# A change to a kernel

A Trainium2 kernel in raw Bass. Each change is traced through the code before it is run; then its result is given, and at the end why.

## The inputs

The reference program's inputs, by name, type and shape:

~~~text
L0_attn_x: float32 [16, 256, 128]
L0_attn_qkv_w: float32 [128, 384]
L0_attn_qkv_b: float32 [384]
L0_attn_out_w: float32 [128, 128]
L0_attn_out_b: float32 [128]
L0_attn_g_attn: float32 [128]
L0_attn_b_attn: float32 [128]
L0_attn_g1: float32 [128]
L0_attn_b1: float32 [128]
L0_attn_g2: float32 [128]
L0_attn_b2: float32 [128]
L0_attn_w_ctx: float32 [128, 128]
L0_attn_w_x: float32 [128, 128]
L0_attn_b_inl: float32 [128]
L0_attn_ff_w1: float32 [128, 512]
L0_attn_ff_b1: float32 [512]
L0_attn_ff_w2: float32 [512, 128]
L0_attn_ff_b2: float32 [128]
L0_ffn_up: float32 [8, 256, 128]
L0_ffn_gate: float32 [8, 256, 128]
L0_ffn_down: float32 [8, 128, 256]
L0_ffn_router: float32 [8, 128]
L0_ffn_w_up_s: float32 [256, 128]
L0_ffn_w_gate_s: float32 [256, 128]
L0_ffn_w_down_s: float32 [128, 256]
L0_c: float32 [16, 128]
L0_wmod: float32 [128, 768]
L1_attn_Wp: float32 [128, 40]
L1_attn_bp: float32 [40]
L1_attn_Wv: float32 [128, 128]
L1_attn_Wo: float32 [128, 128]
L1_ffn_router_w: float32 [128, 8]
L1_ffn_up_w: float32 [7, 128, 512]
L1_ffn_gate_w: float32 [7, 128, 512]
L1_ffn_down_w: float32 [7, 512, 128]
L1_ffn_shared_up_w: float32 [128, 512]
L1_ffn_shared_gate_w: float32 [128, 512]
L1_ffn_shared_down_w: float32 [512, 128]
L1_c: float32 [16, 128]
L1_wmod: float32 [128, 768]
~~~

## The kernel

This version passes the check below. Parts that the changes do not touch are left out, as marked.

~~~python
import concourse.bass as bass
from concourse import mybir
from contextlib import ExitStack
FP32 = mybir.dt.float32
BF16 = mybir.dt.bfloat16
ALU = mybir.AluOpType
ACT = mybir.ActivationFunctionType
AX_X = mybir.AxisListType.X
P = 128
BATCH, SEQ, D = 16, 256, 128
TOK = BATCH * SEQ
CH = 512
NCH = TOK // CH
BPC = CH // SEQ
HEADS0, HD0 = 16, 8
HEADS1, HD1, DEPTH = 8, 16, 5
LEAVES = 2 ** DEPTH
FF = 512
STEPS, DT = 8, 0.1
EPS = 1e-5
E0, HID0 = 8, 256
E1, HID1, R1 = 7, 512, 8
ALPHA = 2.0
TILES = TOK // P
SLOTS = TILES + 7
ROW = D + 2
RING, OUTS = 12, 8
SQ = P // 32
def adaln_kernel(nc, a):
    ctx = ExitStack()
    with ctx:
        def sb(name, shape, dt=FP32):
            return ctx.enter_context(nc.sbuf_tensor(name, shape, dt))
        def sem(name):
            return ctx.enter_context(nc.semaphore(name))
        X = sb("X", [P, TOK])
        H = sb("H", [P, TILES * ROW])
        N = sb("N", [P, TOK])
        ATT = sb("ATT", [P, TOK])
        XS = sb("XS", [P, TOK])
        V = N
# ... lines 42 to 50 left out
        before = sb("before", [P, P])
# ... lines 52 to 81 left out
        VAW = 2 * HEADS0 * 32 + 32
# ... lines 83 to 113 left out
        def table(x, n):
            return x[:, n * 256:(n + 1) * 256].rearrange("p (t e) -> p t e", e=8)
# ... lines 116 to 129 left out
        sorted_rows = [nc.dram_tensor(f"sorted_rows{l}", (SLOTS * P, ROW), FP32) for l in range(2)]
        token_rows = [nc.dram_tensor(f"token_rows{l}", (TOK + SLOTS * P, D), FP32) for l in range(2)]
        PS = ctx.enter_context(nc.psum_tensor("PS", [P, 8, CH], FP32))
        C_QB, C_KB, C_OUTB, C_GA, C_BA, C_G1, C_B1, C_G2, C_B2, C_INL, C_FB2 = range(11)
        def col(n):
            return cols[:, n:n + 1]
# ... lines 136 to 150 left out
        RS = [{n: sem(f"r{l}_{n}") for n in (
            "xt", "logits", "s_gate", "onehot", "counts", "step", "pos",
            "dispatched", "s_up", "s_silu", "s_hidden", "s_sum", "s_x",
            "back", "x")} for l in range(2)]
        slot_sems = {n: sem("r_" + n) for n in ("xt_even", "xt_odd", "eid", "xk", "xf", "gate", "up", "wgate", "wup", "silu", "hidden", "down", "y")}
# ... lines 156 to 163 left out
        LN_AT = (0, 1, 2, 3), (4, 5)
        LN_AT3 = (0, 1, 2), (4, 5)
        LN_AT_U = (6, 7, 4), (5,)
        AHEAD = 4
        XT = (3, 7)
        A_PST, A_PSO, A_PSM = 3, 6, 7
        A_UNITS = 8 * BATCH
        A_LAG = 11
        A_STEPS = 8 * (BATCH + 2)
        F_H, F_Y = 6, 7
        def u_bank(q):
            return 4 + (q % 4 if q < 4 * STEPS else q % 2)
        NORM_STEPS = {8 * (b + 3) + 2 if b < BATCH - 2 else 8 * (b + 2) + 6: b for b in range(BATCH)}
        OUT_STEPS = {8 * (b + 3) + 7 if b < BATCH - 3 else 8 * (b + 3) + 3 if b < BATCH - 2 else 8 * (b + 2) + 7: b
                     for b in range(BATCH)}
        SPREAD_STEPS = {8 * (b + 2) + (6 if b < BATCH - 2 else 5): b for b in range(BATCH)}
        INVERT_STEPS = {8 * (b + 3) if b < BATCH - 2 else 8 * (b + 2) + 5: b for b in range(BATCH)}
        RESIDUAL_STEPS = {8 * (b + 4) + 2 if b < BATCH - 3 else 8 * (b + 3) + (5 if b < BATCH - 2 else 1): b
                          for b in range(BATCH - 1)}
        B_PSO, B_PSX = 6, 7
        ZV = HEADS1 * DEPTH + D
        LN_EXP = "natural_log_exp_and_others"
        LN_MODA0, LN_ATTN, LN_G1, LN_G2, LN_MODB0, LN_MODA1, LN_MODB1 = range(7)
        LNO = 4
        LD_A, LD_M0 = (7 + HEADS0) * 16, 11 * 16
        LD_L1 = (4 + HEADS1) * 16
        MOE = [dict(l=0, E=E0, NH=HID0 // P, HID=HID0, up=up0, gate=gate0, down=down0, rw=rw0, cap=E0 - 1, ln=LN_MODB0),
               dict(l=1, E=E1, NH=HID1 // P, HID=HID1, up=up1, gate=gate1, down=down1, rw=rw1, cap=E1 - 1, ln=LN_MODB1)]
        LOADS = [(SLOTS - r + RING - 1) // RING for r in range(RING)]
        def of_slot(l, k):
            return 16 * (l * LOADS[k % RING] + k // RING + 1)
        @block.sync
        def _(sp):
            def tokens(k):
                s = slice(k * CH, (k + 1) * CH)
                sp.dma_start(X[:, s], a["xT"][:, s]).then_inc(chunk_in[k], 16)
# ... lines 200 to 239 left out
            def tiles(l):
                q = RS[l]
                sp.wait_ge(q["dispatched"], 16 * TILES)
                for k in range(SLOTS):
                    r = k % RING
                    if k >= RING:
                        sp.wait_ge(q["xk"], l * SLOTS + k - RING + 1)
                        sp.wait_ge(q["y"], l * SLOTS + k - RING + 1)
                        sp.wait_ge(q["sent"][r], of_slot(l, k - RING))
                    sp.dma_start(slot_in[:, r, :], sorted_rows[l][k * P:(k + 1) * P, :]).then_inc(q["load"][r], 16)
            def returned(l):
                q = RS[l]
                sp.wait_ge(q["s_x"], NCH)
                for r in range(RING):
                    sp.wait_ge(q["sent"][r], 16 * (l + 1) * LOADS[r])
                for n in range(NCH):
                    sp.dma_start(N[:, n * CH:(n + 1) * CH].rearrange("p (n d) -> p n d", d=D),
                                 token_rows[l][n * CH:(n + 1) * CH, :].rearrange("(n p) d -> p n d", p=P)
                                 ).then_inc(chunk_in[n], 16)
# ... lines 259 to 268 left out
        def _(pe):
            def ln(call, src, ready=None, between=None, at=LN_AT, first=0, last=NCH):
                def centre(k):
                    if ready:
                        ready(k)
                    pe.wait_ge(ln_xn, 8 * call + k + 5 - len(at[0]))
                    nc.tensor.matmul(PS[:, at[0][k % len(at[0])], :], center[:, :], src[:, k * CH:(k + 1) * CH],
                                     start=True, stop=True).then_inc(ln_cen, 1)
# ... lines 277 to 288 left out
            def modulation(l):
                pe.wait_ge(ld_c[l], 32)
                pe.wait_ge(mod_silu, 1)
                for m in range(6):
                    c = (l * 6 + m) * BATCH
                    last = nc.tensor.matmul(PS[:, 7, c:c + BATCH], wmod[:, l, m * D:(m + 1) * D], sc[:, l, :],
                                            start=True, stop=True)
                last.then_inc(mod_ps, 1)
# ... lines 297 to 300 left out
            def idle(n, bank, width=CH):
                for _ in range(n):
                    nc.tensor.matmul(PS[:, bank, 0:width], center[:, :], wmod[:, 0, 0:width], start=True, stop=True)
            def project_qk(b):
                if b:
                    pe.wait_ge(a_va, b)
                pe.wait_ge(ln_out, LNO + 9 + b // BPC)
                x = N[:, b * SEQ:(b + 1) * SEQ]
                nc.tensor.matmul(PS[:, A_PSM, 0:SEQ], wqkv[:, 0:D], x, start=True, stop=True)
                nc.tensor.matmul(PS[:, A_PSM, SEQ:2 * SEQ], wqkv[:, D:2 * D], x, start=True, stop=True).then_inc(a_qkps, 1)
            def first_batch(k):
                if k == 4:
                    pe.wait_ge(ld_a, LD_A)
                    project_qk(0)
            ln(LN_ATTN, H, lambda k: pe.wait_ge(ln_out, LNO + k + 1), first_batch)
            def project_v(b):
                if b:
                    pe.wait_ge(a_m, b)
                else:
                    pe.wait_ge(a_k, 1)
                for n in range(2):
                    m = nc.tensor.matmul(PS[:, A_PSM, n * D:(n + 1) * D], N[:, b * SEQ + n * P:b * SEQ + (n + 1) * P],
                                         wqkv[:, 2 * D:3 * D], start=True, stop=True)
                m.then_inc(a_vps, 1)
            def transpose_maxima(b):
                pe.wait_ge(a_sp, b + 1)
                if b >= 3:
                    pe.wait_ge(a_att, b - 2)
                else:
                    pe.wait_ge(a_k, b + 2)
                for n, block in enumerate((0, 1, 1)):
                    m = nc.tensor.matmul(PS[:, A_PSM, n * P:(n + 1) * P], mxs[:, block, :], identb[:, :],
                                         start=True, stop=True)
                m.then_inc(a_mt, 1)
# ... lines 335 to 361 left out
            def minus_maxima(v):
                b, g, pair = v // 8, v % 8 // 2, (2 * (v % 2), 2 * (v % 2) + 1)
                if v == 0:
                    pe.wait_ge(mod_step, 11)
                    pe.wait_ge(ln_xn, 8 * LN_ATTN + 12)
                if v % 8 == 0:
                    pe.wait_ge(a_m, b + 1)
                if v:
                    pe.wait_ge(a_p, 2 * v - 1)
                for n, j in enumerate(pair):
                    r = slice(32 * j, 32 * j + 32)
                    nc.tensor.matmul(PS[:, A_PST + (2 * v + n) % 3, 0:3 * P], selb[r, g, :], mrow[r, b % 2, :], start=True, stop=True)
# ... lines 374 to 458 left out
            def widen(j):
                t = j // 4
                if j % 4 == 0:
                    pe.wait_ge(ln_out, LNO + 8 * LN_G2 + t + 1)
                if j:
                    pe.wait_ge(f_g, j + 4)
                else:
                    pe.wait_ge(ln_xn, 8 * LN_G2 + 8)
                nc.tensor.matmul(PS[:, F_H, :], w1[:, j % 4 * P:(j % 4 + 1) * P], N[:, t * CH:(t + 1) * CH],
                                 start=True, stop=True).then_inc(f_h, 1)
            def narrow(j):
                if j % 4 == 0:
                    pe.wait_ge(f_hy, j // 4 + 2)
                pe.wait_ge(f_g, j + 5)
                m = nc.tensor.matmul(PS[:, F_Y, :], w2[:, j % 4, :], sqb[:, j % 4, :], start=(j % 4 == 0), stop=(j % 4 == 3),
                                     skip_group_check=True)
                if j % 4 == 3:
                    m.then_inc(f_y, 1)
# ... lines 477 to 498 left out
            def moe(c):
                E, NH, HID, l = c["E"], c["NH"], c["HID"], c["l"]
                up, gate, down, q = c["up"], c["gate"], c["down"], RS[c["l"]]
                down_f = (down[:, :, :, :] if l == 0 else down).rearrange("p e j d -> p (e j d)")
# ... lines 503 to 518 left out
                def shared_in(j):
                    x = N[:, j // NH * CH:(j // NH + 1) * CH]
                    h = slice(j % NH * P, (j % NH + 1) * P)
                    pe.wait_ge(q["s_silu"], j + 1)
                    nc.tensor.matmul(PS[:, j % 2, :], gate[:, E, h], x, start=True, stop=True).then_inc(q["s_gate"], 1)
                    pe.wait_ge(q["s_hidden"], j + 1)
                    nc.tensor.matmul(PS[:, 2 + j % 2, :], up[:, E, h], x, start=True, stop=True).then_inc(q["s_up"], 1)
                def shared_out(j):
                    t, hb = j // NH, j % NH
                    pe.wait_ge(q["s_hidden"], j + 3)
                    if hb == 0 and t >= 2:
                        pe.wait_ge(q["s_x"], t - 1)
                    m = nc.tensor.matmul(PS[:, 4 + t % 2, :], down[:, E, hb, :], rsb[:, j % 2, :],
                                         start=(hb == 0), stop=(hb == NH - 1))
                    if hb == NH - 1:
                        m.then_inc(q["s_sum"], 1)
                shared_in(0)
# ... lines 536 to 541 left out
                nc.tensor.matmul(PS[:, 6, 0:256], beforeb[:, :], oh, start=True, stop=True).then_inc(q["counts"], 1)
                for j in range(1, NCH * NH):
                    shared_in(j)
                    if l == 0 and j == 1:
                        idle(3, 5)
                    shared_out(j - 1)
                shared_out(NCH * NH - 1)
                def first_column(k):
                    return pe.value_load(eid[0:1, k:k + 1], min_val=0, max_val=c["cap"] * HID)
                def turn(k):
                    r = k % RING
                    pe.wait_ge(q["load"][r], of_slot(l, k))
                    if k:
                        pe.wait_ge(q["xf"], l * SLOTS + k)
                    nc.tensor.transpose(PS[:, 7, 0:P], slot_in[:, r, 0:D], ident[:, :]).then_inc(q["xk"], 1)
                def gate_up(k):
# ... lines 558 to 560 left out
                    if k >= 2:
                        pe.wait_ge(q["silu"], l * SLOTS + k - 1)
                    for n in range(NH):
                        m = nc.tensor.matmul(PS[:, b, n * P:(n + 1) * P], wgate[:, b, n * P:(n + 1) * P], xnb[:, b, 0:P],
                                             start=True, stop=True)
                    m.then_inc(q["gate"], 1)
                    pe.wait_ge(q["wup"], l * SLOTS + k + 1)
                    if k >= 2:
                        pe.wait_ge(q["hidden"], l * SLOTS + k - 1)
                    for n in range(NH):
                        m = nc.tensor.matmul(PS[:, 2 + b, n * P:(n + 1) * P], wup[:, b, n * P:(n + 1) * P], xnb[:, b, 0:P],
                                             start=True, stop=True)
                    m.then_inc(q["up"], 1)
                def sum_down(k, e):
                    b = k % 2
                    pe.wait_ge(q["hidden"], l * SLOTS + k + 1)
                    if k:
                        pe.wait_ge(q["y"], l * SLOTS + k)
                    for n in range(NH):
                        m = nc.tensor.matmul(PS[:, 6, 0:D], rsb[:, b, n * P:(n + 1) * P],
                                             down_f[:, bass.ds(e + n * D, D)], start=(n == 0), stop=(n == NH - 1))
                    m.then_inc(q["down"], 1)
                pe.wait_ge(q["eid"], l + 1)
# ... lines 584 to 596 left out
            def turn_back(l, k):
                q = RS[l]
                pe.wait_ge(chunk_in[k], 16 * l + 32)
                if k >= 2:
                    pe.wait_ge(q["x"], k - 1)
                for n in range(4):
                    m = nc.tensor.transpose(PS[:, 6 + k % 2, n * P:(n + 1) * P], N[:, k * CH + n * P:k * CH + (n + 1) * P],
                                            ident[:, :])
                m.then_inc(q["back"], 1)
            pe.wait_ge(ld_m0, LD_M0)
            def ffn_done(k):
                pe.wait_ge(f_x, (1, NCH - 1)[k] if k < 2 else NCH)
            moe(dict(MOE[0], ready_pe=ffn_done))
            def residual_ready(k):
                pe.wait_ge(RS[0]["x"], k + 1)
                if k + AHEAD < NCH:
                    turn_back(0, k + AHEAD)
# ... lines 614 to 619 left out
            def project_zv(b):
                pe.wait_ge(ln_out, LNO + 8 * LN_MODA1 + b // BPC + 1)
                if b:
                    pe.wait_ge(b_va, b)
                else:
                    pe.wait_ge(ln_lv, 8 * LN_MODA1 + 9)
                for n in range(2):
                    last = nc.tensor.matmul(PS[:, 4, n * ZV:(n + 1) * ZV], N[:, b * SEQ + n * P:b * SEQ + (n + 1) * P], wpv[:, :],
                                            start=True, stop=True)
                last.then_inc(b_zv, 1)
            def transpose_leaves(b):
                pe.wait_ge(b_lv, b + 1)
                if b:
                    pe.wait_ge(b_lw, b)
                for g in range(2):
                    for n in range(2):
                        h = n * HEADS1 + 4 * g
                        last = nc.tensor.transpose(PS[:, 5, g * SEQ + n * P:g * SEQ + (n + 1) * P],
                                                   levels[DEPTH][:, h:h + 4, :].rearrange("p h l -> p (h l)"), ident[:, :])
                last.then_inc(b_lt, 1)
            def prefix_sums(b):
                pe.wait_ge(b_lf, b + 1)
                nc.tensor.matmul(PS[:, 5, :], prefix[:, :], lf[:, b % 2, :, :].rearrange("p g t -> p (g t)"),
                                 start=True, stop=True).then_inc(b_w, 1)
# ... lines 644 to 673 left out
            def out_project1(b):
                pe.wait_ge(b_on, b + 1)
                if b:
                    pe.wait_ge(b_x, b)
                for g in range(2):
                    last = nc.tensor.matmul(PS[:, B_PSX, 0:SEQ], wo1[:, g, :], ao1[:, g * SEQ:(g + 1) * SEQ],
                                            start=(g == 0), stop=(g == 1))
                last.then_inc(b_pj, 1)
# ... lines 682 to 711 left out
        def _(act):
# ... lines 713 to 720 left out
                def square(k):
                    act.wait_ge(ln_cen, 8 * call + k + 1)
                    nc.scalar.activation(sqb[:, k % 4, :], PS[:, at[0][k % len(at[0])], :], ACT.Square).then_inc(ln_sq, 1)
# ... lines 724 to 739 left out
            def take_qk(b):
                act.wait_ge(a_qkps, b + 1)
                if b >= 2:
                    act.wait_ge(a_q, 4 * (b - 1))
                if b >= 3:
                    act.wait_ge(a_t, 8 * (b - 2))
                nc.scalar.activation(qs[:, b % 2, :], PS[:, A_PSM, 0:SEQ], ACT.Identity, bias=col(C_QB))
                nc.scalar.activation(kf[:, b % 3, :], PS[:, A_PSM, SEQ:2 * SEQ], ACT.Identity, bias=col(C_KB)).then_inc(a_k, 1)
            ln(LN_ATTN, lambda k: take_qk(0) if k == 5 else None)
            act.wait_ge(ld_a, LD_A)
            def copy_maxima(b):
                act.wait_ge(a_mt, b + 1)
                if b >= 2:
                    act.wait_ge(a_t, 8 * (b - 1))
                nc.scalar.activation(mrow[:, b % 2, :], PS[:, A_PSM, 0:3 * P], ACT.Copy).then_inc(a_m, 1)
            def exps(v):
                w, j = v // 2, 2 * (v % 2)
                act.wait_ge(a_t, v + 1)
                if w >= 2:
                    act.wait_ge(a_av, w - 1)
                for n in range(2):
                    nc.scalar.activation(pw[:, w % 2, j + n, :], PS[:, A_PST + (2 * v + n) % 3, 0:3 * P],
                                         ACT.Exp).then_inc(a_p, 1)
            def keep_weighed(b):
                act.wait_ge(a_av, 4 * b + 4)
                if b:
                    act.wait_ge(a_on, b)
                nc.scalar.activation(av[:, :], PS[:, A_PSO, :], ACT.Copy).then_inc(a_cp, 1)
            def invert_sums(b):
                act.wait_ge(a_sh, b + 1)
                nc.scalar.activation(rec[:, :], rec[:, :], ACT.Ln).then_inc(a_ln, 1)
                act.wait_ge(a_ln, b + 1)
                nc.scalar.activation(rec[:, :], rec[:, :], ACT.Exp, scale=-1.0).then_inc(a_rec, 1)
            def add_bias(b):
                act.wait_ge(a_pj, b + 1)
                nc.scalar.activation(ATT[:, b * SEQ:(b + 1) * SEQ], PS[:, A_PSM, SEQ:2 * SEQ], ACT.Identity,
                                     bias=col(C_OUTB)).then_inc(a_att, 1)
# ... lines 777 to 791 left out
            def bend(q):
                act.wait_ge(i_p, q + 1)
                if 4 <= q < 4 * STEPS:
                    act.wait_ge(i_v, q - 3)
                elif q >= 4 * STEPS + 2:
                    act.wait_ge(i_v, q - 1)
                elif q == 4 * STEPS:
                    act.wait_ge(ln_xn, 8 * LN_G2 + 7)
                nc.scalar.activation(PS[:, u_bank(q), :], PS[:, q % 4, :], ACT.Tanh, bias=col(C_INL)).then_inc(i_u, 1)
            def gelu(j, bank):
                act.wait_ge(f_h, j + 1)
                if j % 4 == 0:
                    act.wait_ge(f_y, j // 4 + 1)
                nc.scalar.activation(sqb[:, j % 4, :], PS[:, bank, :], ACT.Gelu, bias=b1c[:, j % 4:j % 4 + 1]).then_inc(f_g, 1)
# ... lines 806 to 819 left out
            def moe(c):
                NH, HID, l, q = c["NH"], c["HID"], c["l"], RS[c["l"]]
                def keep_rows(k):
                    act.wait_ge(q["xt"], k + 1)
                    nc.scalar.activation(rows[l][:, 4 * k:4 * k + 4, 0:D], PS[:, XT[1], :].rearrange("p (n d) -> p n d", d=D),
                                         ACT.Copy).then_inc(q["xt_odd"], 1)
# ... lines 826 to 828 left out
                if l:
                    act.wait_ge(q["step"], 2)
                    nc.scalar.activation(expl, less, ACT.Exp).then_inc(r_exp, 1)
                for j in range(NCH * NH):
                    act.wait_ge(q["s_gate"], j + 1)
                    act.wait_ge(q["s_hidden"], j + 1)
                    nc.scalar.activation(sqb[:, j % 2, :], PS[:, j % 2, :], ACT.Silu).then_inc(q["s_silu"], 1)
                def silu(k):
                    b = k % 2
                    act.wait_ge(q["gate"], l * SLOTS + k + 1)
                    if k >= 2:
                        act.wait_ge(q["hidden"], l * SLOTS + k - 1)
                    nc.scalar.activation(sqb[:, b, 0:HID], PS[:, b, 0:HID], ACT.Silu).then_inc(q["silu"], 1)
                def weight(k):
                    r = k % RING
                    act.wait_ge(q["down"], l * SLOTS + k + 1)
                    if k >= OUTS:
                        act.wait_ge(q["sent"][(k - OUTS) % RING], of_slot(l, k - OUTS))
                    nc.scalar.activation(slot_out[:, k % OUTS, :], PS[:, 6, 0:D], ACT.Copy,
                                         scale=slot_in[:, r, D + 1:D + 2]).then_inc(q["y"], 1)
                gate_f = c["gate"].rearrange("p e h -> p (e h)")
                def first_column(k):
                    return act.value_load(eid[0:1, k:k + 1], min_val=0, max_val=c["cap"] * HID)
                def fetch_gate(k, e):
                    nc.scalar.activation(wgate[:, k % 2, 0:HID], gate_f[:, bass.ds(e, HID)], ACT.Copy).then_inc(q["wgate"], 1)
# ... lines 854 to 870 left out
            def exp_z(b):
                act.wait_ge(b_z, b + 1)
                nc.scalar.activation(ez[:, :], zb[:, :], ACT.Exp, scale=-1.0).then_inc(b_ez, 1)
            def copy_sums(b):
                act.wait_ge(b_w, b + 1)
                nc.scalar.activation(lw[:, b % 2, :, :].rearrange("p g t -> p (g t)"), PS[:, 5, :], ACT.Copy).then_inc(b_lw, 1)
            def exps_wave(w):
                for i in range(2):
                    act.wait_ge(b_s, 2 * w + i + 1)
                    nc.scalar.activation(pw[:, w % 2, 2 * i:2 * i + 2, :], PS[:, 2 * i:2 * i + 2, 0:3 * P], ACT.Exp,
                                         scale=1.0 / DEPTH).then_inc(b_p, 1)
            def keep_weighed1(b):
                act.wait_ge(b_av, 2 * b + 2)
                if b >= 2:
                    act.wait_ge(b_on, b - 1)
                nc.scalar.activation(av1[:, b % 2, :], PS[:, B_PSO, :], ACT.Copy).then_inc(b_cp, 1)
            def invert_sums1(b):
                act.wait_ge(b_sh, b + 1)
                nc.scalar.activation(rec1[:, b % 2, :], rec1[:, b % 2, :], ACT.Ln).then_inc(b_ln, 1)
                act.wait_ge(b_ln, b + 1)
                nc.scalar.activation(rec1[:, b % 2, :], rec1[:, b % 2, :], ACT.Exp, scale=-1.0).then_inc(b_rec, 1)
# ... lines 892 to 910 left out
        def _(dve):
# ... lines 912 to 915 left out
            for l in range(2):
                nc.vector.sem_inc(RS[l]["s_hidden"], 2)
            nc.vector.sem_inc(credit, 1)
            def modulate(l):
# ... lines 920 to 939 left out
                def settle_chunk(k):
                    dve.wait_ge(ln_xn, 8 * call + k + 5)
                    if scale.shape[1] == 1:
                        m = nc.vector.tensor_scalar(dst[:, k * CH:(k + 1) * CH], xnb[:, k % 4, :], scale, shift,
                                                    ALU.mult, ALU.add)
                    else:
                        for b in range(BPC):
                            n = k * BPC + b
                            m = nc.vector.tensor_scalar(dst[:, n * SEQ:(n + 1) * SEQ], xnb[:, k % 4, b * SEQ:(b + 1) * SEQ],
                                                        scale[:, n:n + 1], shift[:, n:n + 1], ALU.mult, ALU.add)
                    m.then_inc(ln_out, 1)
# ... lines 951 to 971 left out
            def maxima(t):
                g = t % 8 // 2
                for n in range(2):
                    if n and t % 8 == 0 and t:
                        last_part(t // 8 - 1)
                    dve.wait_ge(a_s, 2 * t + n + 1)
                    j, x = 2 * (t % 2) + n, PS[:, (2 * t + n) % 3, :]
                    nc.vector.tensor_tensor_reduce(x[:, 0:SEQ], x[:, 0:SEQ], above[:, :], 1.0, -3e38, ALU.add, ALU.max,
                                                   mx[:, t // 8 % 2, 1, j, g:g + 1])
                    nc.vector.tensor_tensor_reduce(x[:, SEQ:SEQ + P], x[:, SEQ:SEQ + P], above[:, P:SEQ], 1.0, -3e38,
                                                   ALU.add, ALU.max, mx[:, t // 8 % 2, 0, j, g:g + 1]).then_inc(a_mx, 1)
            parts = mxs[:, :, :].rearrange("p n (j g s) -> p n j g s", j=4, s=HD0)
            def split_maxima(b):
                dve.wait_ge(a_mx, 16 * b + 16)
                if b:
                    dve.wait_ge(a_mt, b)
                nc.vector.tensor_copy(parts[:, :, :, :, 0], mx[:, b % 2, :, :, :]).then_inc(a_st, 1)
                dve.wait_ge(a_st, 3 * b + 1)
                nc.vector.tensor_tensor(mxr[:, :, :, :], mx[:, b % 2, :, :, :], parts[:, :, :, :, 0], ALU.subtract).then_inc(a_st, 1)
                nc.vector.tensor_tensor(parts[:, :, :, :, 1], mx[:, b % 2, :, :, :], parts[:, :, :, :, 0],
                                        ALU.subtract).then_inc(a_st, 1)
            def last_part(b):
                dve.wait_ge(a_st, 3 * b + 3)
                nc.vector.tensor_tensor(parts[:, :, :, :, 2], mxr[:, :, :, :], parts[:, :, :, :, 1],
                                        ALU.subtract).then_inc(a_sp, 1)
            def values(b):
                o = b % 3 * VAW
                dve.wait_ge(a_vps, b + 1)
                if b >= 3:
                    dve.wait_ge(a_av, 4 * (b - 2))
                nc.vector.tensor_tensor(region[:, o:o + 2 * HEADS0 * 32].rearrange("p (k c) -> p k c", c=32)[:, :, 16:24],
                                        PS[:, A_PSM, 0:2 * D].rearrange("p (k d) -> p k d", d=HD0),
                                        vb[:, :, :].rearrange("p n (h d) -> p (n h) d", d=HD0), ALU.add).then_inc(a_va, 1)
            def spread_sums(b):
                dve.wait_ge(a_cp, b + 1)
                if b:
                    dve.wait_ge(a_on, b)
                nc.vector.stream_shuffle(rec[:, :], av[:, :], [16 * (p // 16) + 8 + p % 8 for p in range(32)]).then_inc(a_sh, 1)
            def normalise(b):
                dve.wait_ge(a_rec, b + 1)
                if b:
                    dve.wait_ge(a_pj, b)
                nc.vector.tensor_tensor(ao[:, :], av[:, :], rec[:, :], ALU.mult).then_inc(a_on, 1)
# ... lines 1015 to 1035 left out
            def step_of(q):
                return q // (4 * STEPS), q // 4 % STEPS, q % 4
            def drive(q):
                half, n, k = step_of(q)
                s = slice((4 * half + k) * CH, (4 * half + k + 1) * CH)
                dve.wait_ge(i_u, q + 1)
                if n:
                    dve.wait_ge(i_x, q - 3)
                m = nc.vector.scalar_tensor_tensor(out=PS[:, u_bank(q), :] if n else V[:, s], in0=XS[:, s], scalar=-DT * DT,
                                                   in1=PS[:, u_bank(q), :], op0=ALU.mult, op1=ALU.add)
                m.then_inc(i_d if n else i_v, 1)
            def velocity(q):
                half, n, k = step_of(q)
                s = slice((4 * half + k) * CH, (4 * half + k + 1) * CH)
                if n:
                    dve.wait_ge(i_d, half * 4 * (STEPS - 1) + 4 * (n - 1) + k + 1)
                    nc.vector.scalar_tensor_tensor(out=V[:, s], in0=V[:, s], scalar=1.0 - DT, in1=PS[:, u_bank(q), :],
                                                   op0=ALU.mult, op1=ALU.add).then_inc(i_v, 1)
            def settle(c):
                s = slice(c * CH, (c + 1) * CH)
                dve.wait_ge(i_x, c // 4 * 4 * STEPS + 4 * (STEPS - 1) + c % 4 + 1)
                nc.vector.scalar_tensor_tensor(out=H[:, s], in0=XS[:, s], scalar=DT * DT, in1=H[:, s],
                                               op0=ALU.mult, op1=ALU.add).then_inc(i_h, 1)
            def feed(t, bank):
                s = slice(t * CH, (t + 1) * CH)
                dve.wait_ge(f_y, t + 2)
                nc.vector.scalar_tensor_tensor(out=H[:, s], in0=PS[:, bank, :], scalar=col(C_FB2), in1=H[:, s],
                                               op0=ALU.add, op1=ALU.add).then_inc(f_hy, 1)
                dve.wait_ge(f_hy, t + 3)
                for n in range(t * BPC, (t + 1) * BPC):
                    s = slice(n * SEQ, (n + 1) * SEQ)
                    last = nc.vector.scalar_tensor_tensor(out=X[:, s], in0=H[:, s], scalar=gab[:, 0, n:n + 1], in1=X[:, s],
                                                          op0=ALU.mult, op1=ALU.add)
                last.then_inc(f_x, 1)
# ... lines 1070 to 1094 left out
            def gated(l, n, ps):
                return nc.vector.scalar_tensor_tensor(out=X[:, n * SEQ:(n + 1) * SEQ], in0=ps,
                                                      scalar=gab[:, 2 * l + 1, n:n + 1], in1=X[:, n * SEQ:(n + 1) * SEQ],
                                                      op0=ALU.mult, op1=ALU.add)
            def moe(c):
                E, NH, HID, l, q = c["E"], c["NH"], c["HID"], c["l"], RS[c["l"]]
                def keep_rows(k):
                    dve.wait_ge(q["xt"], k + 1)
                    nc.vector.tensor_copy(rows[l][:, 4 * k:4 * k + 4, 0:D],
                                          PS[:, XT[0], :].rearrange("p (n d) -> p n d", d=D)).then_inc(q["xt_even"], 1)
# ... lines 1105 to 1111 left out
                def shared_next(n):
                    for j in range(todo[0], min(todo[0] + n, NCH * NH)):
                        dve.wait_ge(q["s_silu"], j + 3)
                        dve.wait_ge(q["s_up"], j + 1)
                        nc.vector.tensor_tensor(rsb[:, j % 2, :], sqb[:, j % 2, :], PS[:, 2 + j % 2, :],
                                                ALU.mult).then_inc(q["s_hidden"], 1)
                        if j and j % NH == 0:
                            add_shared(j // NH - 1)
                    todo[0] += n
                def add_shared(t):
                    dve.wait_ge(q["s_sum"], t + 1)
                    for b in range(BPC):
                        m = gated(l, t * BPC + b, PS[:, 4 + t % 2, b * SEQ:(b + 1) * SEQ])
                    m.then_inc(q["s_x"], 1)
                done = [0]
                def link(ins):
                    done[0] += 1
                    ins.then_inc(q["step"], 1)
                    dve.wait_ge(q["step"], done[0])
                def over(x, shape):
                    return x.to_broadcast(shape)
                def last_axis(x):
                    return x.rearrange("p (n o) -> p n o", o=1)
# ... lines 1135 to 1164 left out
                link(nc.vector.tensor_scalar(padded[:, 0:8], runs[:, :, TILES - 1], float(P - 1), None, ALU.add))
                link(nc.vector.tensor_scalar(padded[:, 8:16], padded[:, 0:8], -P, None, ALU.bitwise_and))
                link(nc.vector.tensor_copy(starts, padded[:, 8:16]))
                link(nc.vector.tensor_tensor_scan(ends, keep[:, 0, 1:9], starts, 0.0, ALU.mult, ALU.add))
                link(nc.vector.tensor_tensor(base, ends, starts, ALU.subtract))
                if l:
                    shared_next(1)
                link(nc.vector.tensor_tensor(place, runs.rearrange("p e t -> p t e"), rest, ALU.add))
                link(nc.vector.tensor_tensor(place, place, over(base.rearrange("p (o f) -> p o f", o=1), T8), ALU.add))
                link(nc.vector.tensor_tensor(place, place, onehot, ALU.mult))
                if l:
                    shared_next(1)
                link(nc.vector.reduce_sum(place_f, place, AX_X))
                nc.vector.tensor_copy(pos[:, :], place_f).then_inc(q["pos"], 1)
                ge = steps8.rearrange("p (m e) -> p m e", e=8)
                link(nc.vector.tensor_tensor(ge, over(last_axis(tile_starts[:, :]), [P, 40, 8]),
                                             over(ends.rearrange("p (o f) -> p o f", o=1), [P, 40, 8]), ALU.is_ge))
                link(nc.vector.reduce_sum(small[:, 0, :], ge, AX_X))
                nc.vector.tensor_scalar(eid[:, :], small[:, 0, :], float(c["cap"]), float(HID), ALU.min,
                                        ALU.mult).then_inc(q["eid"], 1)
                shared_next(NCH * NH - todo[0])
                add_shared(NCH - 1)
                def gate_hidden(k):
                    b = k % 2
                    dve.wait_ge(q["silu"], l * SLOTS + k + 1)
                    dve.wait_ge(q["up"], l * SLOTS + k + 1)
                    if k >= 2:
                        dve.wait_ge(q["down"], l * SLOTS + k - 1)
                    nc.vector.tensor_tensor(rsb[:, b, 0:HID], sqb[:, b, 0:HID], PS[:, 2 + b, 0:HID],
                                            ALU.mult).then_inc(q["hidden"], 1)
                def copy_x(k):
                    dve.wait_ge(q["xk"], l * SLOTS + k + 1)
                    nc.vector.tensor_copy(xnb[:, k % 2, 0:P], PS[:, 7, 0:P]).then_inc(q["xf"], 1)
                up_f = c["up"].rearrange("p e h -> p (e h)")
                def first_column(k):
                    return dve.value_load(eid[0:1, k:k + 1], min_val=0, max_val=c["cap"] * HID)
                def fetch_up(k, e):
                    nc.vector.tensor_copy(wup[:, k % 2, 0:HID], up_f[:, bass.ds(e, HID)]).then_inc(q["wup"], 1)
                dve.wait_ge(q["eid"], l + 1)
                columns = {k: first_column(k) for k in range(3)}
                fetch_up(0, columns[0])
                fetch_up(1, columns[1])
                copy_x(0)
                copy_x(1)
                for k in range(SLOTS):
                    gate_hidden(k)
                    if k + 2 < SLOTS:
                        copy_x(k + 2)
                        fetch_up(k + 2, columns[k + 2])
                    if k + 3 < SLOTS:
                        columns[k + 3] = first_column(k + 3)
            def add_routed(l, k):
                dve.wait_ge(RS[l]["back"], k + 1)
                for b in range(BPC):
                    m = gated(l, k * BPC + b, PS[:, 6 + k % 2, b * SEQ:(b + 1) * SEQ])
                m.then_inc(RS[l]["x"], 1)
            dve.wait_ge(ld_m0, LD_M0)
            nc.vector.tensor_tensor(beforeb[:, :], before[:, :], ones[:, :], ALU.subtract).then_inc(r_fix, 1)
            nc.vector.tensor_copy(onesb[:, :], ones[:, :]).then_inc(r_fix, 1)
            nc.vector.memset(keep[:, :, :], 1.0).then_inc(r_fix, 1)
            dve.wait_ge(r_fix, 3)
            nc.vector.memset(keep[:, :, 0:1], 0.0).then_inc(r_fix, 1)
            dve.wait_ge(r_fix, 4)
            moe(MOE[0])
            for k in range(AHEAD):
                add_routed(0, k)
            ln(LN_MODA1, N, mod[:, 1, 1, :], mod[:, 1, 0, :],
               ahead=lambda k: add_routed(0, k + AHEAD) if k + AHEAD < NCH else None)
            dve.wait_ge(ld_l1, LD_L1)
            def values1(b):
                dve.wait_ge(b_zv, b + 1)
                zv = PS[:, 4, 0:2 * ZV].rearrange("p (n z) -> p n z", n=2)
                nc.vector.tensor_tensor(zb[:, :].rearrange("p (n z) -> p n z", n=2), zv[:, :, 0:HEADS1 * DEPTH], bp[:, :, :], ALU.add).then_inc(b_z, 1)
                if b >= 4:
                    dve.wait_ge(b_av, 2 * (b - 3))
                nc.vector.tensor_copy(va1[:, b % 4, :, :, 0:HD1],
                                      zv[:, :, HEADS1 * DEPTH:].rearrange("p n (h d) -> p n h d", d=HD1)).then_inc(b_va, 1)
            def leaves(b):
                dve.wait_ge(b_ez, b + 1)
                L = b * 6
                nc.vector.tensor_scalar(ez[:, :], ez[:, :], 1.0, None, ALU.add).then_inc(b_st, 1)
                dve.wait_ge(b_st, L + 1)
                e = ez[:, :].rearrange("p (h d o) -> p h d o", d=DEPTH, o=1)
                nc.vector.reciprocal(pq[:, :, :, 0:1], e).then_inc(b_st, 1)
                dve.wait_ge(b_st, L + 2)
                nc.vector.tensor_scalar(pq[:, :, :, 1:2], pq[:, :, :, 0:1], -1.0, 1.0, ALU.mult, ALU.add).then_inc(b_st, 1)
                for d in range(2, DEPTH + 1):
                    dve.wait_ge(b_st, L + d + 1)
                    m = 2 ** (d - 1)
                    up = (pq[:, :, 0, :] if d == 2 else levels[d - 1][:, :, :]).rearrange("p h (m o) -> p h m o", o=1)
                    step = pq[:, :, d - 1:d, :]
                    last = nc.vector.tensor_tensor(levels[d][:, :, :].rearrange("p h (m o) -> p h m o", o=2),
                                                   up.to_broadcast([P, 2 * HEADS1, m, 2]),
                                                   step.to_broadcast([P, 2 * HEADS1, m, 2]), ALU.mult)
                    last.then_inc(b_lv if d == DEPTH else b_st, 1)
            def copy_leaves(b):
                dve.wait_ge(b_lt, b + 1)
                nc.vector.tensor_copy(lf[:, b % 2, :, :].rearrange("p g t -> p (g t)"), PS[:, 5, :]).then_inc(b_lf, 1)
            def spread_sums1(b):
                dve.wait_ge(b_cp, b + 1)
                if b >= 2:
                    dve.wait_ge(b_on, b - 1)
                nc.vector.stream_shuffle(rec1[:, b % 2, :], av1[:, b % 2, :], [16 + p % 16 for p in range(32)]).then_inc(b_sh, 1)
            def normalise1(b):
                dve.wait_ge(b_rec, b + 1)
                if b:
                    dve.wait_ge(b_pj, b)
                nc.vector.tensor_tensor(ao1[:, :], av1[:, b % 2, :], rec1[:, b % 2, :], ALU.mult).then_inc(b_on, 1)
            def residual1(b):
                dve.wait_ge(b_pj, b + 1)
                s = slice(b * SEQ, (b + 1) * SEQ)
                nc.vector.scalar_tensor_tensor(out=X[:, s], in0=PS[:, B_PSX, 0:SEQ], scalar=gab[:, 2, b:b + 1],
                                               in1=X[:, s], op0=ALU.mult, op1=ALU.add).then_inc(b_x, 1)
            values1(0)
            leaves(0)
            values1(1)
            copy_leaves(0)
            leaves(1)
            values1(2)
            for b in range(BATCH):
                if b + 1 < BATCH:
                    copy_leaves(b + 1)
                if b >= 3:
                    residual1(b - 3)
                if b + 2 < BATCH:
                    leaves(b + 2)
                if b:
                    spread_sums1(b - 1)
                if b >= 2:
                    normalise1(b - 2)
                if b + 3 < BATCH:
                    values1(b + 3)
            spread_sums1(BATCH - 1)
            residual1(BATCH - 3)
            normalise1(BATCH - 2)
            residual1(BATCH - 2)
            normalise1(BATCH - 1)
            residual1(BATCH - 1)
            dve.wait_ge(b_x, BATCH)
            moe(MOE[1])
            for k in range(NCH):
                add_routed(1, k)
        @block.gpsimd
        def _(pool):
            def cut(v):
                w, j = v // 2, 2 * (v % 2)
                pool.wait_ge(a_p, 2 * v + 2)
                x = pw[:, w % 2, j:j + 2, :]
                for k in range(2):
                    m = nc.gpsimd.affine_select(x[:, :, SEQ * k:SEQ * k + P], x[:, :, SEQ * k:SEQ * k + P], [[0, 2], [1, P]],
                                                ALU.is_ge, 0.0, base=0, channel_multiplier=-1)
                m.then_inc(a_cut, 1)
            def mask_queries(b, g):
                pool.wait_ge(a_k, b + 1)
                if b >= 3:
                    pool.wait_ge(a_t, 8 * (b - 2))
                nc.gpsimd.tensor_scalar(qm[:, b % 3, g, :], qs[:, b % 2, :], qmask[:, g:g + 1], None, ALU.mult).then_inc(a_q, 1)
            def residual(b):
                pool.wait_ge(a_att, b + 1)
                s = slice(b * SEQ, (b + 1) * SEQ)
                nc.gpsimd.tensor_tensor(H[:, s], H[:, s], ATT[:, s], ALU.add).then_inc(a_h, 1)
            def cut1(n):
                w, u = n // 2, 2 * (n % 2)
                pool.wait_ge(b_p, n + 1)
                x = pw[:, w % 2, u:u + 2, :]
                for k in range(2):
                    m = nc.gpsimd.affine_select(x[:, :, SEQ * k:SEQ * k + P], x[:, :, SEQ * k:SEQ * k + P], [[0, 2], [1, P]],
                                                ALU.is_ge, 0.0, base=0, channel_multiplier=-1)
                m.then_inc(b_cut, 1)
            nc.gpsimd.memset(wo1[:, :, :], 0.0).then_inc(wo_zero, 1)
            nc.gpsimd.memset(wout[:, :, :], 0.0).then_inc(va_ones, 1)
            nc.gpsimd.memset(region[:, 0:3 * VAW], 0.0).then_inc(va_ones, 1)
            nc.gpsimd.memset(mxs[:, :, :], 0.0).then_inc(va_ones, 1)
            pool.wait_ge(va_ones, 3)
            for n in range(3):
                nc.gpsimd.memset(region[:, n * VAW:n * VAW + 2 * HEADS0 * 32].rearrange("p (k c) -> p k c", c=32)[:, :, 24:32],
                                 1.0).then_inc(va_ones, 1)
            for g in range(4):
                mask_queries(0, g)
            for t in range(A_STEPS):
                b, u, v = t // 8, t % 8, t - A_LAG
                if 0 <= v < A_UNITS:
                    cut(v)
                if u >= 6 and b + 1 < BATCH:
                    mask_queries(b + 1, u - 6)
                if u in (1, 3) and 1 <= b < BATCH:
                    mask_queries(b, 2 + u // 2)
                if t in RESIDUAL_STEPS:
                    residual(RESIDUAL_STEPS[t])
            residual(BATCH - 1)
            for q in range(STEPS * NCH):
                c = 4 * (q // (4 * STEPS)) + q % 4
                s = slice(c * CH, (c + 1) * CH)
                pool.wait_ge(i_v, q + 1)
                nc.gpsimd.tensor_tensor(XS[:, s], XS[:, s], V[:, s], ALU.add).then_inc(i_x, 1)
            def moe(c):
                l, q = c["l"], RS[c["l"]]
                pool.wait_ge(q["pos"], 1)
                pool.wait_ge(r_fill, 32)
                for n in range(TILES):
                    nc.gpsimd.indirect_dma_start(sorted_rows[l][:, :], bass.IndirectOffsetOnAxis(pos[:, n:n + 1], 0),
                                                 rows[l][:, n, :], None).then_inc(q["dispatched"], 16)
                def send(k):
                    r = k % RING
                    pool.wait_ge(q["y"], l * SLOTS + k + 1)
                    nc.gpsimd.indirect_dma_start(
                        token_rows[l][:, :], bass.IndirectOffsetOnAxis(slot_in[:, r, D:D + 1].bitcast(mybir.dt.int32), 0),
                        slot_out[:, k % OUTS, :], None).then_inc(q["sent"][r], 16)
                for k in range(SLOTS):
                    send(k)
            moe(MOE[0])
            pool.wait_ge(RS[0]["x"], NCH)
            nc.gpsimd.memset(va1[:, :, :, :, HD1:], 1.0).then_inc(va_ones, 1)
            for n in range(4 * BATCH):
                cut1(n)
            moe(MOE[1])
def kernel(**inputs):
    import numpy as np
    import ml_dtypes
    import concourse.bacc as _bacc
    from concourse.bass_utils import run_bass_kernel_spmd as _run
    g = {k: np.asarray(v) for k, v in inputs.items()}
    f = np.float32
    nc = _bacc.Bacc("TRN2", target_bir_lowering=False, num_devices=1)
    arr = {}
    arr["xT"] = g["L0_attn_x"].reshape(TOK, D).T
    arr["cT"] = np.stack([g["L0_c"].T, g["L1_c"].T], 1)
    arr["wmod"] = np.stack([g["L0_wmod"], g["L1_wmod"]], 1)
    names = ["L0_attn_out_b", "L0_attn_g_attn", "L0_attn_b_attn", "L0_attn_g1", "L0_attn_b1", "L0_attn_g2",
             "L0_attn_b2", "L0_attn_b_inl", "L0_attn_ff_b2"]
    qb = g["L0_attn_qkv_b"].reshape(3, D)
    arr["cols"] = np.stack([qb[0], qb[1]] + [g[n] for n in names] + [np.zeros(D, f)] * 5, 1)
    arr["center"] = (np.eye(D) - 1.0 / D).astype(f)
    arr["meanm"] = np.full((D, D), 1.0 / D, f)
    arr["ident"] = np.eye(P, dtype=f)
    arr["identb"] = np.eye(P).astype(ml_dtypes.bfloat16)
    q, k = np.arange(P)[:, None], np.arange(P)[None, :]
    arr["maskqk"] = np.where(k > q, -1e30, 0.0).astype(ml_dtypes.bfloat16)
    arr["maskkq"] = np.where(k < q, -1e30, 0.0).astype(ml_dtypes.bfloat16)
    arr["qmask"] = np.where((np.arange(P)[:, None] % 32) // HD0 == np.arange(4)[None, :], HD0 ** -0.5, 0.0).astype(f)
    arr["vb"] = np.broadcast_to(qb[2], (P, 2, D))
    arr["wqkv"] = g["L0_attn_qkv_w"]
    arr["wout"] = g["L0_attn_out_w"]
    arr["wctx"] = g["L0_attn_w_ctx"]
    arr["wx"] = g["L0_attn_w_x"]
    arr["w1"] = g["L0_attn_ff_w1"]
    arr["w2"] = g["L0_attn_ff_w2"].reshape(FF // P, P, D).transpose(1, 0, 2)
    arr["b1c"] = g["L0_attn_ff_b1"].reshape(FF // P, P).T
    up = np.concatenate([g["L0_ffn_up"], g["L0_ffn_w_up_s"][None]], 0)
    gate = np.concatenate([g["L0_ffn_gate"], g["L0_ffn_w_gate_s"][None]], 0)
    down = np.concatenate([g["L0_ffn_down"], g["L0_ffn_w_down_s"][None]], 0)
    arr["up0"] = up.transpose(2, 0, 1)
    arr["gate0"] = gate.transpose(2, 0, 1)
    arr["down0"] = down.reshape(E0 + 1, D, HID0 // P, P).transpose(3, 0, 2, 1)
    arr["rw0"] = g["L0_ffn_router"].T
    up = np.concatenate([g["L1_ffn_up_w"], g["L1_ffn_shared_up_w"][None]], 0)
    gate = np.concatenate([g["L1_ffn_gate_w"], g["L1_ffn_shared_gate_w"][None]], 0)
    down = np.concatenate([g["L1_ffn_down_w"], g["L1_ffn_shared_down_w"][None]], 0)
    arr["up1"] = up.transpose(1, 0, 2)
    arr["gate1"] = gate.transpose(1, 0, 2)
    arr["down1"] = down.reshape(E1 + 1, HID1 // P, P, D).transpose(2, 0, 1, 3)
    arr["rw1"] = g["L1_ffn_router_w"]
    arr["wp"] = g["L1_attn_Wp"]
    arr["bp"] = np.broadcast_to(g["L1_attn_bp"], (P, 2, HEADS1 * DEPTH))
    arr["wv1"] = g["L1_attn_Wv"]
    arr["wo1"] = g["L1_attn_Wo"]
    x = np.arange(LEAVES)[:, None] ^ np.arange(LEAVES)[None, :]
    arr["prefix"] = np.kron(np.eye(SQ), np.sum([x < 2 ** n for n in range(DEPTH)], 0)).astype(f)
    arr["rank"] = np.broadcast_to(8.0 - np.arange(8), (P, 8)).astype(f)
    arr["before"] = np.triu(np.ones((P, P), f), 1)
    arr["ones"] = np.ones((P, P), f)
    arr["upto"] = np.broadcast_to(np.tril(np.ones((8, 8), f)), (P, 8, 8))
    arr["tile_starts"] = np.broadcast_to(np.arange(40) * P, (P, 40)).astype(f)
    arr["tile_ids"] = np.broadcast_to(np.arange(40), (P, 40)).astype(f)
    arr["token_ids"] = (np.arange(TILES)[None, :] * P + np.arange(P)[:, None]).astype(np.int32)
    empty = np.zeros((SLOTS * P, ROW), f)
    empty.view(np.int32)[:, D] = TOK + np.arange(SLOTS * P)
    arr["empty_rows"] = empty
    arrays, args = {}, {}
    for n, v in arr.items():
        v = np.ascontiguousarray(v)
        arrays[n + "_dram"] = v
        args[n] = nc.dram_tensor(n + "_dram", v.shape, mybir.dt.from_np(v.dtype), kind="ExternalInput").ap()
    args["out"] = nc.dram_tensor("out_dram", (D, TOK), FP32, kind="ExternalOutput").ap()
    adaln_kernel(nc, args)
    r = _run(nc, [arrays], core_ids=[0])
    return np.ascontiguousarray(r.results[0]["out_dram"].T).reshape(BATCH, SEQ, D)
~~~

## The check

Each version is built for the chip and then run in the instruction-level simulator with its race detector on. The run must end, and the outputs must be finite and agree with the reference within bounds. A version can fail by a data race, a semaphore race, a deadlock, NaN or inf, wrong values, a read of memory that it has not written, or a refusal by the build. The simulator fills memory that was never written with NaN and refuses most reads of bytes that still belong to an earlier tile.

## Change 1, to the kernel above

~~~diff
--- before.py
+++ after.py
@@ -1362,6 +1362,7 @@
                 pool.wait_ge(q["pos"], 1)
                 pool.wait_ge(r_fill, 32)
                 for n in range(TILES):
+                    pool.wait_ge(q["s_hidden"], n * 7 // 8 + 3)
                     nc.gpsimd.indirect_dma_start(sorted_rows[l][:, :], bass.IndirectOffsetOnAxis(pos[:, n:n + 1], 0),
                                                  rows[l][:, n, :], None).then_inc(q["dispatched"], 16)
                 def send(k):
~~~

### Trace

1. The diff has one hunk, in `moe` of the gpsimd block. Before each of the 32 indirect DMAs that scatter `rows[l][:, n, :]` into `sorted_rows[l]`, the Pool queue now also runs `pool.wait_ge(q["s_hidden"], n * 7 // 8 + 3)`. It touches semaphore `s_hidden` of layer l and the start time of the increments on `dispatched`. No buffer, shape, bank or operand changes.

2. Name and scope. `l, q = c["l"], RS[c["l"]]` makes `q["s_hidden"]` the per-layer semaphore `r{l}_s_hidden`, created in the `RS` list. Each layer has its own, and Pool runs `moe` once per layer, so no value carries over from layer 0 to layer 1.

3. Thresholds. Python reads the expression as `(n * 7) // 8 + 3`. For n = 0 it gives 3, n = 1 gives 3, n = 2 gives 4, n = 16 gives 14 + 3 = 17, n = 18 gives 126 // 8 + 3 = 18, n = 19 gives 133 // 8 + 3 = 19, and n = 31 gives 217 // 8 + 3 = 30. TILES = 4096 / 128 = 32, so n does reach 31.

4. Who raises the semaphore? At the start of the vector block, `nc.vector.sem_inc(RS[l]["s_hidden"], 2)` gives 2. The other printed increment is in `shared_next`: `nc.vector.tensor_tensor(rsb[:, j % 2, :], ...).then_inc(q["s_hidden"], 1)`, once per j. The range is `range(todo[0], min(todo[0] + n, NCH * NH))`, so j never reaches `NCH * NH`, however many calls to `shared_next` sit in the omitted lines of the vector `moe`.

5. Layer 1 total. HID1 = 512 gives NH = 4, NCH = 8, hence 32 increments and a final value of 34. The largest threshold is 30. These waits can be met if the increments do not themselves depend on the dispatch, which step 7 examines.

6. Layer 0 total. `NH=HID0 // P` is 256 // 128 = 2, so there are 8 * 2 = 16 increments and a final value of 18. A cross-check on the other engines: the PE's last `shared_out(15)` waits for `s_hidden` at 15 + 3 = 18, and ScalarE's last silu waits for 15 + 1 = 16. Both agree with a ceiling of 18. The thresholds exceed 18 from n = 19 on. Could an omitted line raise it further? Parts of `moe` are not printed, but an extra increment would shift the counts that `sqb` and `rsb` reuse depends on, and the printed producer and consumers balance exactly at 18. The forecast rests on those.

7. Do the increments depend on the dispatch? For j they need `s_silu` at j + 1 + 2 or so and `s_up` at j + 1, fed by PE `shared_in` and ScalarE silu, all before the slot phase. None of the printed ones waits on `dispatched`. After `pos`, the vector queue still runs `shared_next(NCH * NH - todo[0])`, so 18 is in fact reached in layer 0. Tiles n = 0 to 18 are therefore issued, and the loop then stops at n = 19 with the semaphore at 18 against a needed 19.

8. What follows the stall? `dispatched` receives 19 * 16 = 304. In `tiles(0)` the sync queue holds at `sp.wait_ge(q["dispatched"], 16 * TILES)`, which is 512. No `slot_in` load is issued, so PE `turn(0)` waits for `q["load"][0]` at `of_slot(0, 0)` = 16, `xk` stays at 0, and the vector queue waits in `copy_x(0)`. Pool never gets to `send`, so `token_rows` is not written and the layer cannot end. Nothing downstream of Pool raises `s_hidden` for layer 0, so the wait has no rescue.

9. Does some race come first? The added wait only delays the scatters, which read `rows[l]` and `pos` and write `sorted_rows[l]`, and what Pool issues after them; the earlier waits on `pos` and `r_fill` remain. The increments of `s_hidden` all come from the vector block, first the `sem_inc` of 2, then the multiplies, each gated by further waits on PE and ScalarE. A `wait_ge` added on Pool clears and raises nothing. No new conflict arises. The semaphore is legal for Pool to wait on, and no space is used.

10. Weighing. The ceiling of 18 in layer 0 against thresholds of 19 to 30 is independent of schedule and hits on every run. The expression fits layer 1 (34 available, 30 needed) but not layer 0, where NH is half. The forecast is a hang in the first MoE, with Pool stuck at tile 19 and the sync, PE and vector queues waiting behind it.

Verdict before the run: it deadlocks (chance of passing: 2 in 100).

### Result

The version deadlocked.

~~~text
DeadlockException: Deadlock detected!
simulate(): machine quiescent with 10 timeline(s) still parked — deadlock:
  Core 0: PL is stuck at I-16971 (RegisterMove, just before kernel.py:1366): r0_s_hidden (Sem185) is 18 and must be >= 19. Everything found on this core that adds to it has run; DVE I-13830 (TensorTensor, kernel.py:1116) is the last in program order.
  Core 0: PE is stuck at I-3799 (Matmult, kernel.py:556): r_load0 (Sem218) is 0 and must be >= 16. SP I-127 (DMACopy, kernel.py:249) would add 16, but SP is stuck at it; 7 more instructions would add to it.
  Core 0: DVE is stuck at I-13873 (TensorCopy, kernel.py:1197): r_xk (Sem208) is 0 and must be >= 1. PE I-3799 (Matmult, kernel.py:556) would add 1, but PE is stuck at it; 77 more instructions would add to it.
  Core 0: ACT is stuck at I-9971 (Activation, kernel.py:841): r_gate (Sem210) is 0 and must be >= 1. PE I-3806 (Matmult, kernel.py:564) would add 1, but comes 5 instructions after I-3799, where PE is stuck; 77 more instructions would add to it.
  Core 0: SP is stuck at I-127 (DMACopy, kernel.py:249): r0_dispatched (Sem182) is 304 and must be >= 512. PL I-16972 (DMACopy, kernel.py:1366) would add 16, but comes 1 inst
~~~

## Trying a fix

Step 6 found it: the message's PL wait at `r0_s_hidden`, 18 against 19, is tile 19 of layer 0, where NH is 2. A repair must scale the threshold by `c["NH"]`, so layer 0 is paced within its 18 and layer 1 keeps its thresholds.

~~~diff
--- before.py
+++ after.py
@@ -1363,5 +1363,5 @@
                 pool.wait_ge(r_fill, 32)
                 for n in range(TILES):
-                    pool.wait_ge(q["s_hidden"], n * 7 // 8 + 3)
+                    pool.wait_ge(q["s_hidden"], n * 7 * c["NH"] // 32 + 3)
                     nc.gpsimd.indirect_dma_start(sorted_rows[l][:, :], bass.IndirectOffsetOnAxis(pos[:, n:n + 1], 0),
                                                  rows[l][:, n, :], None).then_inc(q["dispatched"], 16)
~~~

With NH = 2 the last threshold is 31 * 14 // 32 + 3 = 16, below 18. With NH = 4 it is 31 * 28 // 32 + 3 = 30, as before, below 34. The printed increments do not wait for `dispatched`, and all come from the vector queue, so no semaphore race is expected. The remaining risk is a layer 1 fault that the first hang hid, such as a dependence in a left-out line; it seems small. Chance of passing: 95 in 100.

The patched version passed the check.

The run confirms that the waits of both layers can be met and that no race or wrong value follows in the simulator; the patched version was not run on a chip. The patch cures the fault and keeps a wait before every scatter. It gives up some of the change's pacing in layer 0: from n = 2 on the thresholds there are lower, ending at 16. No other printed place needs mending. Scaling by `c["NH"]` was not the only possible repair: a threshold capped at `NCH * c["NH"] + 2` would also stay within each layer's total and leave layer 1 as it is.

## Why change 1 failed

The deciding rule is arithmetic from the code: a wait must not ask for more than the seed plus all increments that can reach it. In layer 0 that sum is `NCH * NH` + 2 with NH = 2. Before the change, this Pool loop waited only for `pos` and `r_fill`, so none of its own thresholds had to fit a count that depends on NH. The Trainium skill's page "Debugging Trainium Hangs" names unsatisfiable semaphore waits as a cause of hangs, so a chip would hang too (not run).

The trace in hindsight. The forecast of a hang was right. Step 6 decided it, and step 8 followed the stall through the sync, PE and vector queues as reported. The message adds ScalarE, which step 8 did not name: it waits for `r_gate`, whose increment comes after the `turn(0)` where PE is stuck. Step 6 left open whether an omitted line raises `s_hidden` further, and step 7 relied on the printed increments. The message settles this: everything found that adds to the semaphore has run. The passing run of the patched version, whose layer 1 thresholds are those of the change, bears out step 5.

To carry over. When a wait is added in code shared by several layers, compare its largest threshold with the seed plus all increments for each layer separately, using that layer's own trip count.
